# A change to a kernel

A Trainium2 kernel in raw Bass. Each change is traced through the code before it is run; then its result is given, and at the end why.

## The inputs

From the reference program:

~~~python
kernel_name = 'mk_cond_seq_d4_seqx_r4_4664d1'
~~~

The reference program's inputs, by name, type and shape:

~~~text
x: float32 [16, 256, 256]
condB_dt: float32 [16]
itok_B_0_15: int32 [16]
condB_t: float32 [16]
itok_B_34_63: int32 [16]
fside_Bx16xSxS_0: float32 [16, 16, 256, 256]
mask_Bx1xSxS_bk0: bool [16, 1, 256, 256]
L0_cond_A_grid: float32 [2, 256, 256]
L0_cond_B_grid: float32 [3, 256, 256]
L1_cond_down_W: float32 [64, 256]
L1_cond_down_b: float32 [64]
L1_cond_up_W: float32 [256, 64]
L1_cond_up_b: float32 [256]
L1_cond_expert_W: float32 [16, 64, 64]
L1_cond_expert_b: float32 [16, 64]
L1_cond_domain_emb: float32 [16, 64]
L1_cond_ln_gamma: float32 [256]
L1_cond_ln_beta: float32 [256]
L2_cond_W1: float32 [128, 512]
L2_cond_b1: float32 [512]
L2_cond_W2: float32 [512, 512]
L2_cond_b2: float32 [512]
L2_cond_Wsc: float32 [512, 256]
L2_cond_bsc: float32 [256]
L2_cond_Wsh: float32 [512, 256]
L2_cond_bsh: float32 [256]
L2_cond_gamma: float32 [256, 256]
L2_cond_beta: float32 [256, 256]
L2_cond_W_in: float32 [256, 256]
L2_cond_b_in: float32 [256]
L2_cond_W_out: float32 [256, 256]
L2_cond_b_out: float32 [256]
L3_cond_W_ada: float32 [256, 512]
L3_cond_b_ada: float32 [512]
L3_cond_Wq: float32 [256, 256]
L3_cond_bq: float32 [256]
L3_cond_Wk: float32 [256, 256]
L3_cond_bk: float32 [256]
L3_cond_Wv: float32 [256, 256]
L3_cond_bv: float32 [256]
L3_cond_Wo: float32 [256, 256]
L3_cond_bo: float32 [256]
L3_cond_W1: float32 [256, 1024]
L3_cond_b1: float32 [1024]
L3_cond_W2: float32 [1024, 256]
L3_cond_b2: float32 [256]
L3_cond_g2: float32 [256]
L3_cond_beta2: float32 [256]
~~~

## The kernel

This version passes the check below. Parts that the changes do not touch are left out, as marked.

~~~python
from contextlib import ExitStack
import numpy as np
import concourse.bass as bass
from concourse import mybir
ALU = mybir.AluOpType
ACT = mybir.ActivationFunctionType
AXX = mybir.AxisListType.X
F32 = mybir.dt.float32
BF16 = mybir.dt.bfloat16
I32 = mybir.dt.int32
U8 = mybir.dt.uint8
P = 128
B, S, D = 16, 256, 256
PAIRS = B // 2
H, DH = 16, 16
# ... lines 16 to 20 left out
NC = 8
# ... lines 22 to 27 left out
CH = 2
NCH = 2 * H // CH
RING = 4
HALO = 32
LEAD = 1
HEADS = 2 * H
Q_PART = [2, 1, 0, 1, 0, 0]
K_PART = [0, 1, 2, 0, 1, 0]
Q_PLACE = [2 - part for part in Q_PART]
STACK_RUNS = [(0, 3), (3, 2), (5, 1)]
STACK = len(Q_PART) * DH
MAGIC = 12582912.0
PI2_A = 6.28125
PI2_B = float(np.float32(np.round((2 * np.pi - PI2_A) * 2.0**21) / 2.0**21))
PI2_C = float(2 * np.pi - PI2_A - PI2_B)
# ... lines 43 to 49 stand in the diff
      "store": (51, 51), "prods_p": (1, 14), "prods": (1, 13), "diffs": (2, 15), "edges": (3, 15), "l0": (4, 17),
      "x1": (5, 18), "relu": (5, 18), "x1_turn": (6, 20), "x1T": (6, 20), "res1": (7, 29), "down": (8, 21),
      "hid": (8, 21), "expert": (9, 22), "expT": (8, 21), "up": (9, 23), "xs": (9, 23), "inv0": (11, 31),
      "x2": (10, 24), "stat0": (10, 25), "avg0": (11, 26), "var0": (11, 27), "inv1": (13, 32), "x2_turn": (12, 28),
      "aff0": (12, 28), "x2b": (13, 35), "y0": (12, 28), "w_in": (13, 29), "z": (14, 31), "avg1": (16, 32),
      "var1": (16, 32), "inv2": (16, 38), "aff1": (17, 33), "y1": (17, 33), "w_out": (19, 35), "x3": (19, 36),
# ... lines 56 to 62 stand in the diff
            "x1_turn": (3, 20), "x1T": (6, 15), "res1": (0, 21), "down": (4, 20), "hid": (6, 15), "expert": (5, 20),
            "expT": (7, 15), "up": (6, 21), "xs": (5, 19), "inv0": (1, 24), "x2": (8, 20), "stat0": (8, 21),
            "avg0": (13, 24), "var0": (9, 28), "inv1": (8, 28), "x2_turn": (14, 28), "aff0": (10, 29),
            "x2b": (4, 25), "y0": (7, 31), "w_in": (15, 29), "z": (12, 31), "avg1": (15, 33), "var1": (13, 32),
            "inv2": (11, 35), "aff1": (13, 33), "y1": (7, 33), "w_out": (18, 35), "x3": (17, 36), "inv3": (15, 39),
# ... lines 68 to 76 left out
END = 2 * SLOTS
STEPS = FB // 2
GROUP = 8
GROUPS = HEADS // GROUP
BATCHES = HEADS // BATCH
ORDER = [0, 2, 4, 6, 1, 3, 5, 7]
PR = 2
SIG = 1.702
WARM = {"begin": 50, ("w_in", 0): 8}
def wait_alone(eng, sem, value):
    eng.wait_ge(sem, value)
    eng.nop(nofuse=True)
# ... lines 89 to 91 left out
def adapter_to_attention_kernel(nc, i, out):
    with ExitStack() as keep:
        def sb(name, shape, dt=F32):
            return keep.enter_context(nc.sbuf_tensor(name, shape, dt))
        def sem(name):
            return keep.enter_context(nc.semaphore(name))
        ident = sb("ident", [P, P])
        identb = sb("identb", [P, P], BF16)
        mean_mat = sb("mean_mat", [P, P])
        half_neg = sb("half_neg", [P, 2])
        zero_eps = sb("zero_eps", [P, 2])
# ... lines 103 to 109 stand in the diff
        down_b = sb("down_b", [P, 1])
        upT = sb("upT", [P, 2, D])
        gammaT = sb("gammaT", [P, 2, S])
        betaT = sb("betaT", [P, 2, S])
        w_in = sb("w_in", [P, 2, D])
        w_out = sb("w_out", [P, 2, D])
        wq, wk, wv, wo = (sb(n, [P, 2, D]) for n in ("wq", "wk", "wv", "wo"))
        w1 = sb("w1", [P, 2, FF])
        w2 = sb("w2", [P, FB, D])
        b_in, bq, bk, g2, beta2 = (sb(n, [P, 2]) for n in ("b_in", "bq", "bk", "g2", "beta2"))
        b1 = sb("b1", [P, FB])
        b1s = sb("b1s", [P, FB])
# ... lines 122 to 127 stand in the diff
        rows_dram = nc.dram_tensor("rows_dram", [B, 2 * D], F32, kind="Internal").ap()
        eb = sb("eb", [P, B])
        dt_row = sb("dt_row", [P, B])
        sel_dram = nc.dram_tensor("sel_dram", [B, A, A], F32, kind="Internal").ap()
        part_dram = nc.dram_tensor("part_dram", [2, 2, 3, D, S], BF16, kind="Internal").ap()
        cb1, cb2 = sb("cb1", [P, 4]), sb("cb2", [P, 4])
        cb = sb("cb", [P, NC])
# ... lines 135 to 150 left out
        bufs = sb("front", [P, 2, 9, 2, D])
        p_a0, p_b0, p_b1, p_b2, p_u, p_w, X1, X3, x1 = ([bufs[:, b, n] for b in range(2)] for n in range(9))
# ... lines 153 to 158 left out
        x2T = p_a0
        yT = p_w
        zT = X1
# ... lines 162 to 176 left out
        bias = sb("bias", [P, RING, CH * 2, S])
        mask_raw = sb("mask_raw", [P, 4, S], U8)
        mask_add = sb("mask_add", [P, 4, S], BF16)
        nmax = sb("nmax", [P, HEADS, 2])
        Pr = sb("Pr", [P, PR, 2, S])
        PT = sb("PT", [P, BATCH, 2, S])
        rsum = sb("rsum", [P, GROUPS, 2, GROUP])
# ... lines 184 to 191 left out
        x5 = sb("x5", [P, 4, D])
# ... lines 193 to 213 left out
        G, SP_, TP = (keep.enter_context(nc.psum_tensor(n, [P, 2, 512], F32))
# ... lines 215 to 217 left out
        GF = [G[:, b, :].rearrange("p (c s) -> p c s", c=2) for b in range(2)]
        Ft = FP[:, :].rearrange("p (t n) -> p t n", t=2)
        SB, TB = ([x[:, b, :].rearrange("p (t n) -> p t n", t=2) for b in range(2)] for x in (SP_, TP))
        END_W1 = [TB[0], TB[1], SB[1], GF[0]]
        END_W2 = [GF[1][:, 0, :], SB[0][:, 1, :]]
        a_loaded, l0_loaded, adapter_loaded, norm_loaded, film_loaded, qkv_loaded, back_loaded = (
            sem(n) for n in ("a_loaded", "l0_loaded", "adapter_loaded", "norm_loaded",
                             "film_loaded", "qkv_loaded", "back_loaded"))
        tab_zero, const_set, idn, up_zero, id_ok, enc_ok, sin_ok, se_ok = (
            sem(n) for n in ("tab_zero", "const_set", "idn", "up_zero", "id_ok", "enc_ok", "sin_ok", "se_ok"))
# ... lines 228 to 234 stand in the diff
        h2_raw_ok, h2_tr, cond_raw_ok, cond_tr = (sem(n) for n in ("h2_raw_ok", "h2_tr", "cond_raw_ok", "cond_tr"))
        rows_tr, rows_ok, rows_stored, x4_ok = (sem(n) for n in ("rows_tr", "rows_ok", "rows_stored", "x4_ok"))
        ada_loaded = [sem(f"ada_loaded{b}") for b in range(2)]
        f_loaded, ew_loaded = ([sem(f"{n}{b}") for b in range(2)] for n in ("f_loaded", "ew_loaded"))
        mask_loaded = sem("mask_loaded")
        bias_loaded = [sem(f"bias_loaded{n}") for n in range(RING)]
        prods = sem("prods")
        l0_in, l0_mm, x1_pre, x1_ok, x1_tr, x1T_ok = (
            sem(n) for n in ("l0_in", "l0_mm", "x1_pre", "x1_ok", "x1_tr", "x1T_ok"))
        down_mm, hid_ok, exp_mm, expT_ok, up_mm, res1_ok = (
            sem(n) for n in ("down_mm", "hid_ok", "exp_mm", "expT_ok", "up_mm", "res1_ok"))
        x2_ok, x2_tr, win_mm, x2b_ok, wout_mm, xn3_ok, x3_tr, x4T_ok, V_ok = (
            sem(n) for n in ("x2_ok", "x2_tr", "win_mm", "x2b_ok", "wout_mm", "xn3_ok", "x3_tr", "x4T_ok", "V_ok"))
# ... lines 248 to 256 stand in the diff
        mask_ok, identb_ok = sem("mask_ok"), sem("identb_ok")
        score_mm, biased, prob_ok, pt_tr, pt_ok, pv_mm, ctx_ok = (
            sem(n) for n in ("score_mm", "biased", "prob_ok", "pt_tr", "pt_ok", "pv_mm", "ctx_ok"))
        ctx_tr, spread_ok, ctxT_ok, wo_mm, x5_ok, hn_ok, hn_tr, hT_ok = (
            sem(n) for n in ("ctx_tr", "spread_ok", "ctxT_ok", "wo_mm", "x5_ok", "hn_ok", "hn_tr", "hT_ok"))
        x5b_ok, w1_mm, tanh_ok, ff_ok, w2_mm, out_ok = (
            sem(n) for n in ("x5b_ok", "w1_mm", "tanh_ok", "ff_ok", "w2_mm", "out_ok"))
        done = {n: sem(f"{n}_links") for n in ("front", "back")}
# ... lines 265 to 272 left out
        def mat(name):
# ... lines 274 to 276 left out
        def bc(ap, n):
            return window(ap, 0, [[0, n], list(ap.ap[1])])
# ... lines 279 to 281 left out
        def bank(step, j, b, m=0):
            if not ends(j, b):
                return Ft
            return END_W1[m] if step == "w1" else {"ctx": GF[0], "wo": GF[1], "hn": SB[0]}[step]
        def ff_at(j, b):
            return end_ffT if ends(j, b) else ffT
        def tanh_at(j, b, m):
# ... lines 289 to 297 stand in the diff
                    if not first:
                        back(j - 1, n + SLOTS)
                    back(j, n)
# ... lines 301 to 314 stand in the diff
        def slot(step, j, b):
            return (AT_FIRST if j == 0 and step in AT_FIRST else AT_LAST if j == PAIRS - 1 and step in AT_LAST else AT)[step][b]
        def seqs(step, j, n):
            return [b for b in range(2) if slot(step, j, b) == n]
        def once(step, j, n):
            return j == 0 and AT_FIRST[step][0] == n
# ... lines 321 to 327 left out
        def lagged(j, n, lag, with_back):
            if n >= lag:
                return (j, n - lag) if n - lag < HEADS else None
            return (j - 1, n - lag + HEADS) if with_back else None
        class Links:
            def __init__(self, eng, name):
                self.eng, self.name, self.n = eng, name, 0
            def __call__(self, ins, alone=False):
                self.n += 1
                ins.then_inc(done[self.name], 1)
                if alone:
                    wait_alone(self.eng, done[self.name], self.n)
                else:
                    self.eng.wait_ge(done[self.name], self.n)
        @block.sync
        def _(sp):
# ... lines 344 to 350 left out
            def load_stacks(j, b, g):
# ... lines 352 to 354 left out
                for w, order in enumerate((Q_PLACE, K_PART)):
                    for s, count in STACK_RUNS:
                        src = part_in[w, b, order[s] * DH:(order[s] + count) * DH, mine]
# ... lines 358 to 435 left out
        def _(pool):
# ... lines 437 to 446 left out
            def front(j, n):
# ... lines 448 to 474 left out
                for b in seqs("x2b", j, n):
                    if not later(j):
                        pool.wait_ge(film_loaded, 4 * 16)
                    pool.wait_ge(x2_ok, 2 * j + b + 1)
                    nc.gpsimd.tensor_tensor(x2b[b], x2[b], bc(b_out[:, :], 2), ALU.add).then_inc(x2b_ok, 1)
# ... lines 480 to 483 left out
                for b in seqs("x4", j, n):
# ... lines 485 to 489 left out
                    nc.gpsimd.tensor_tensor(half, xn3[b], bc(ada[:, 0:D], 2), ALU.mult).then_inc(x4_ok, 1)
                    pool.wait_ge(x4_ok, 2 * (2 * j + b) + 1)
                    nc.gpsimd.tensor_tensor(half, half, bc(ada[:, D:2 * D], 2), ALU.add).then_inc(x4_ok, 1)
            def back(j, n):
                for b in seqs("ctx_spread", j, n):
                    pool.wait_ge(ctx_ok, LEAD + GROUPS * j + GROUPS // 2 * (b + 1))
# ... lines 496 to 498 left out
                    nc.gpsimd.tensor_copy(spread[:, :], window(rinv[:, 2 * b, :, :], 0, [[1, 4 * GROUP], [0, DH]])
# ... lines 500 to 503 left out
                for b in seqs("x5b", j, n):
                    if not later(j):
                        pool.wait_ge(back_loaded, 7 * 16)
# ... lines 507 to 513 stand in the diff
                if n == AT["mask"][1] and with_back:
                    next_mask(j, 1)
            nc.gpsimd.memset(ident[:, :], 0.0).then_inc(idn, 1)
# ... lines 517 to 529 stand in the diff
            def row_stats(link, src, st, m, v, v_ok):
                tiles = src.shape[1]
                for t in range(tiles):
                    ins = nc.vector.bn_stats(out=st[:, t, :], in_=src[:, t, :])
# ... lines 534 to 537 left out
                nc.vector.tensor_scalar(v, m[:, :, 1], EPS, None, ALU.add).then_inc(v_ok, 1)
# ... lines 539 to 543 left out
            def whole_stats(link, b, x):
# ... lines 545 to 549 left out
                nc.vector.scalar_tensor_tensor(out=square, in0=mean, scalar=mean, in1=square,
                                               op0=ALU.mult, op1=ALU.add).then_inc(mstat_ok[b], 1)
            def whole_var(link, b, count):
                dve.wait_ge(mstat_mm[b], count)
                nc.vector.tensor_tensor(gs[:, b, :], G[:, b, 0:2], zero_eps[:, :], ALU.add).then_inc(mstat_read[b], 1)
                dve.wait_ge(mstat_read[b], count)
                link(nc.vector.tensor_tensor(nmr[:, b:b + 1], gs[:, b, 0:1], gs[:, b, 0:1], ALU.mult))
                nc.vector.tensor_tensor(var[:, b, 0:1], gs[:, b, 1:2], nmr[:, b:b + 1], ALU.subtract).then_inc(var_ok[b], 1)
            def affine(link, dst, src, b):
                link(nc.vector.scalar_tensor_tensor(out=dst, in0=src, scalar=gs[:, b, 0:1], in1=gammaT[:, :, :],
                                                    op0=ALU.subtract, op1=ALU.mult))
                nc.vector.scalar_tensor_tensor(out=dst, in0=dst, scalar=rstd[:, b, 0:1], in1=betaT[:, :, :],
                                               op0=ALU.mult, op1=ALU.add).then_inc(affine_ok[b], 1)
            inner, left, right = slice(1, D - 1), slice(0, D - 2), slice(2, D)
            def front(j, n):
                if once("s_trig", j, n):
# ... lines 566 to 578 left out
                    src = ang
                    for part in (PI2_A, PI2_B, PI2_C):
                        link(nc.vector.scalar_tensor_tensor(out=red[:, :, :], in0=turns[:, :, :], scalar=-part,
                                                            in1=src[:, :, :], op0=ALU.mult, op1=ALU.add))
                        src = red
# ... lines 584 to 616 left out
                if once("s_h2t", j, n):
                    dve.wait_ge(h2_tr, 1)
                    for m in range(4):
                        nc.vector.tensor_scalar(h2[:, m, 0:B], FP[:, P + m * TILE:P + m * TILE + B], cb2[:, m:m + 1], None,
                                                ALU.add).then_inc(h2_ok, 1)
                if once("s_cond", j, n):
                    dve.wait_ge(cond_mm, 1)
                    nc.vector.tensor_copy(cond_raw, SP_[:, 0, 0:2 * P]).then_inc(cond_raw_ok, 1)
                if once("s_condt", j, n):
                    dve.wait_ge(cond_tr, 1)
                    for m in range(NC):
                        one = 1.0 if C_ONESC <= m < C_SHIFT3 else 0.0
# ... lines 629 to 634 stand in the diff
                    nc.vector.tensor_copy(rows[:, 0:D], SP_[0:B, 1, 0:D]).then_inc(rows_ok, 1)
                    nc.vector.tensor_tensor(rows[:, D:2 * D], SP_[0:B, 1, D:2 * D], bo[0:B, :], ALU.add).then_inc(rows_ok, 1)
                for b in seqs("prods", j, n):
# ... lines 638 to 641 left out
                    for dst, g in ((p_b0, gB0), (p_b2, gB2), (p_u, gU), (p_w, gW)):
# ... lines 643 to 662 left out
                for b in seqs("x1", j, n):
                    mine = slice(2 * b, 2 * b + 2)
                    dve.wait_ge(l0_in, 2 * j + b + 1)
                    dve.wait_ge(l0_mm, 2 * j + b + 1)
# ... lines 667 to 675 left out
                for b in seqs("x2", j, n):
                    mine = slice(2 * b, 2 * b + 2)
                    dve.wait_ge(rstd_ok[b], 4 * j + 1)
# ... lines 679 to 682 left out
                    nc.vector.tensor_tensor(x2[b], x2[b], bc(ln_b[:, :], 2), ALU.add).then_inc(x2_ok, 1)
# ... lines 684 to 686 left out
                for k in range(2):
                    if k == 1:
                        for b in seqs("z", j, n):
                            dve.wait_ge(win_mm, 2 * j + b + 1)
                            if not later(j):
                                dve.wait_ge(film_loaded, 4 * 16)
# ... lines 693 to 695 left out
                            whole_stats(link, b, zT[b])
                    for b in seqs(("var0", "var1")[k], j, n):
                        whole_var(link, b, 2 * j + k + 1)
                    for b in seqs(("aff0", "aff1")[k], j, n):
                        dve.wait_ge(rstd_ok[b], 4 * j + k + 2)
                        if k == 0:
# ... lines 702 to 707 stand in the diff
                    dve.wait_ge(x2b_ok, 2 * j + b + 1)
                    link(nc.vector.tensor_tensor(x3[b], GF[b], x2b[b], ALU.add))
                    row_stats(link, x3[b], stats[:, mine, :], mv[:, mine, :], var[:, b, :], var_ok[b])
                for b in seqs("xn3", j, n):
                    mine = slice(2 * b, 2 * b + 2)
                    dve.wait_ge(rstd_ok[b], 4 * j + 4)
# ... lines 714 to 724 left out
                for b in seqs("V", j, n):
                    dve.wait_ge(qkv_mm[2], 2 * j + b + 1)
                    if later(j):
                        dve.wait_ge(pv_mm, LEAD + (j - 1) * BATCHES + (b + 1) * BATCHES // 2)
                    else:
                        dve.wait_ge(ones_set, 1)
# ... lines 731 to 737 left out
            def back(j, n):
                for b in seqs("ctx_scale", j, n):
                    mine = slice(b * S, (b + 1) * S)
                    dve.wait_ge(ctx_tr, 2 * j + b + 1)
                    nc.vector.tensor_tensor(ctxT[:, :, mine], bank("ctx", j, b), ctxU[:, :, mine], ALU.mult).then_inc(ctxT_ok, 1)
                for b in seqs("x5", j, n):
                    half = slice(2 * b, 2 * b + 2)
                    dve.wait_ge(wo_mm, LEAD + 2 * j + b + 1)
                    dve.wait_ge(x4_ok, 2 * (2 * j + b + 1))
                    if later(j):
                        dve.wait_ge(stored[b], 16 * j)
                    nc.vector.tensor_tensor(x5[:, half, :], bank("wo", j, b), x4[:, half, :], ALU.add).then_inc(x5_ok, 1)
# ... lines 750 to 752 left out
                for b in seqs("hn", j, n):
                    half = slice(2 * b, 2 * b + 2)
                    dve.wait_ge(back_rstd_ok, 2 * j + b + 1)
                    row_norm(ff_at(j, b)[:, 0:2, :], x5[:, half, :], back_mv[:, half, :], back_rstd[:, half, 0]).then_inc(hn_ok, 1)
                for b, m in pieces("ff", j, n):
                    dve.wait_ge(tanh_ok, (2 * j + b) * STEPS + m + 1)
                    pair = ff_at(j, b)[:, 2 * m:2 * m + 2, :].rearrange("p f n -> p (f n)")
                    nc.vector.scalar_tensor_tensor(out=pair, in0=tanh_at(j, b, m), scalar=1.0, in1=pair,
                                                   op0=ALU.add, op1=ALU.mult).then_inc(ff_ok, 1)
                for b in seqs("out", j, n):
# ... lines 763 to 765 left out
                    if not ends(j, b):
                        nc.vector.tensor_tensor(half, Ft, half, ALU.add).then_inc(out_ok, 1)
                        continue
# ... lines 769 to 775 stand in the diff
                dve.nop(nofuse=True)
                for q in range(2):
                    t = bias[:, c % RING, 2 * (n % CH) + q, :]
                    nc.vector.tensor_tensor_reduce(
# ... lines 780 to 800 stand in the diff
            nc.vector.memset(etab, 0.0).then_inc(tab_zero, 1)
# ... lines 802 to 809 stand in the diff
                ins = nc.scalar.activation(dst, src, ACT.Identity, bias=b, scale=scale)
                if done_sem is not None:
                    ins.then_inc(done_sem, 1)
            def front(j, n):
                if once("s_sel", j, n):
# ... lines 815 to 818 left out
                    evac(eb[:, :], SP_[:, 1, 0:B], eb_ok)
                if once("s_h1", j, n):
                    act.wait_ge(h1_mm, 1)
                    for m in range(4):
                        nc.scalar.activation(h1[:, m, 0:B], CP[:, m * B:(m + 1) * B], ACT.Silu,
                                             bias=cb1[:, m:m + 1]).then_inc(h1_ok, 1)
                if once("s_bq", j, n):
# ... lines 826 to 831 stand in the diff
                    nc.scalar.mul(w2[:, :, :], w2[:, :, :], 0.5).then_inc(scaled, 1)
                    act.wait_ge(scaled, 3)
                for b in seqs("relu", j, n):
                    act.wait_ge(x1_pre, LEAD + 2 * j + b + 1)
# ... lines 836 to 839 left out
                for b in seqs("hid", j, n):
# ... lines 841 to 843 left out
                    nc.scalar.activation(hidT[b], GF[b][:, 0, 0:P], ACT.Gelu, bias=down_b[:, 0:1]).then_inc(hid_ok, 1)
                for b in seqs("expT", j, n):
# ... lines 846 to 848 left out
                    evac(expT[b], GF[b][:, 1, 0:P], expT_ok, b=eb[:, 2 * j + b:2 * j + b + 1])
                for k in range(2):
# ... lines 851 to 863 stand in the diff
                        evac(x4T[:, c, b * S:(b + 1) * S], GF[b][:, c, :], x4T_ok if c else None,
                             scale=cond[:, 2 * j + b, C_ONESC + c:C_ONESC + c + 1], b=cond[:, 2 * j + b, C_SHIFT3 + c:C_SHIFT3 + c + 1])
                for w in range(2):
                    for b in seqs(("qf", "kf")[w], j, n):
                        act.wait_ge(qkv_mm[w], 2 * j + b + 1)
                        for c in range(2):
                            evac(qkf[w][b][:, c, :], GF[b][:, c, :], qk_ok[w] if c else None,
                                 scale=(DH ** -0.5, 1.0)[w], b=(bq, bk)[w][:, c:c + 1])
# ... lines 872 to 876 left out
            def back(j, n):
# ... lines 878 to 882 left out
                for b, m in pieces("h1", j, n):
# ... lines 884 to 886 left out
                    for e in range(2):
                        f = 2 * m + e
                        nc.scalar.activation(tanh_at(j, b, m)[:, e * S:(e + 1) * S], bank("w1", j, b, m)[:, e, :], ACT.Tanh,
                                             bias=b1s[:, f:f + 1], scale=SIG / 2)
                    for e in range(2):
                        f = 2 * m + e
                        ins = nc.scalar.activation(ff_at(j, b)[:, f, :], bank("w1", j, b, m)[:, e, :], ACT.Identity, bias=b1[:, f:f + 1])
                    ins.then_inc(tanh_ok, 1)
# ... lines 895 to 913 stand in the diff
                act.wait_ge(pt_tr, LEAD + j * HEADS + m + 1)
                if m % BATCH == 0:
                    act.wait_ge(pv_mm, LEAD + j * BATCHES + m // BATCH)
                nc.scalar.activation(PT[:, m % BATCH, :, :].rearrange("p c q -> p (c q)"),
                                     TP[:, m % 2, :], ACT.Identity).then_inc(pt_ok, 1)
            for s in (x4T_ok, prob_ok, pt_ok):
                act.sem_inc(s, LEAD)
            for dst, src in ((tb[:, :], i["condB_t"].partition_broadcast(P)),
                             (t3i[:, :], i["itok_B_34_63"].partition_broadcast(P)), (fc[:, :], i["enc_cols"])):
                act.dma_start(dst, src).then_inc(trig_loaded, 16)
# ... lines 924 to 934 left out
            for dst, src in ((cb1[:, :], i["L2_cond_b1"]), (cW1, i["L2_cond_W1"])):
                act.dma_start(dst, src).then_inc(c1_loaded, 16)
            for dst, src, loaded in ((halfB, gB1[:, :, :], gB1_in), (halfA, gA1, gA1_in)):
                act.wait_ge(loaded, 16)
                nc.scalar.mul(dst, src, 0.5).then_inc(halves, 1)
            act.wait_ge(gB2_in, 16)
            nc.scalar.mul(gB2[:, :, :], gB2[:, :, :], 0.5).then_inc(halves, 1)
            act.wait_ge(enc_ok, 1)
            nc.scalar.activation(sn[:, :, :], red[:, :, :], ACT.Sin).then_inc(sin_ok, 1)
            for dst, name in ((gradT, "gradT"), (lapT, "lapT")):
                act.dma_start(dst[:, :, :], mat(name)).then_inc(l0_loaded, 16)
            act.wait_ge(sin_ok, 1)
            nc.scalar.activation(se[:, :, 0:B], sn[:, 1:3, :], ACT.Silu).then_inc(se_ok, 1)
            act.dma_start(downT[:, :, :], mat("downT")).then_inc(adapter_loaded, 16)
            act.wait_ge(up_zero, 2)
            for t in range(2):
                act.dma_start(upT[t * A:(t + 1) * A, t, :], i["upT"]).then_inc(adapter_loaded, 16)
# ... lines 952 to 958 stand in the diff
        def _(pe):
            def turned(dst, src):
                for t in range(2):
                    for c in range(2):
                        ins = pe.transpose(dst[:, c, t * P:(t + 1) * P], src[:, t, c * P:(c + 1) * P], ident[:, :])
                return ins
            def warm(where):
                for _ in range(WARM.get(where, 0)):
                    pe.matmul(CP[:, 0:P], mean_mat[:, :], mean_mat[:, :], start=True, stop=True)
# ... lines 968 to 979 left out
            def front(j, n):
# ... lines 981 to 987 left out
                if once("s_h2", j, n):
                    pe.wait_ge(c2_loaded, 2 * 16)
                    pe.wait_ge(h1_ok, 4)
                    for c in range(4):
                        for m in range(4):
                            ins = pe.matmul(FP[m * TILE:(m + 1) * TILE, 0:P], h1[:, c, :], cW2[:, c, m * P:(m + 1) * P],
# ... lines 994 to 1000 stand in the diff
                    pe.wait_ge(id_ok, 1)
                    for k in range(2):
# ... lines 1003 to 1028 left out
                if once("s_rows", j, n):
                    pe.wait_ge(cond_ok, NC)
                    pe.wait_ge(eb_ok, 1)
                    for m in range(4):
                        ins = pe.transpose(SP_[0:B, 1, m * P:(m + 1) * P], cond[:, :, C_ONESC + m], ident[:, :])
                    ins.then_inc(rows_tr, 1)
                for b in seqs("l0", j, n):
                    if not later(j):
# ... lines 1037 to 1057 stand in the diff
                for b in seqs("down", j, n):
                    pe.wait_ge(x1T_ok, 2 * j + b + 1)
                    if not later(j):
                        pe.wait_ge(adapter_loaded, 6 * 16)
                    for c in range(2):
                        for t in range(2):
                            ins = pe.matmul(GF[b][t * A:(t + 1) * A, 0, 0:P], downT[:, c, :],
# ... lines 1065 to 1078 left out
                for k in range(2):
                    for b in seqs(("avg0", "avg1")[k], j, n):
                        if not later(j):
                            warm((("avg0", "avg1")[k], b))
                        pe.wait_ge(mstat_ok[b], 2 * j + k + 1)
                        pe.matmul(G[:, b, 0:2], mean_mat[:, :], ms[:, b, :], start=True, stop=True).then_inc(mstat_mm[b], 1)
                    if k == 0:
                        for b in seqs("x2_turn", j, n):
                            pe.wait_ge(mstat_read[b], 2 * j + 1)
                            turned(GF[b], x2[b]).then_inc(x2_tr, 1)
                        for b in seqs("w_in", j, n):
                            if not later(j):
# ... lines 1091 to 1097 stand in the diff
                    pe.wait_ge(y_ok[b], 2 * j + 2)
                    by_token(w_out, yT[b], b).then_inc(wout_mm, 1)
                for b in seqs("x3_turn", j, n):
                    if not later(j):
                        warm(("x3_turn", b))
                    pe.wait_ge(xn3_ok, 2 * j + b + 1)
                    turned(GF[b], xn3[b]).then_inc(x3_tr, 1)
                for b in seqs("q", j, n):
                    if not later(j):
                        warm(("q", b))
                    pe.wait_ge(x4T_ok, LEAD + 2 * j + b + 1)
                    if not later(j):
                        pe.wait_ge(qkv_loaded, 7 * 16)
                    by_feature(wq, x4T[:, :, b * S:(b + 1) * S], b).then_inc(qkv_mm[0], 1)
                for b in seqs("k", j, n):
                    pe.wait_ge(qk_ok[0], 2 * j + b + 1)
                    by_feature(wk, x4T[:, :, b * S:(b + 1) * S], b).then_inc(qkv_mm[1], 1)
                for b in seqs("v", j, n):
                    pe.wait_ge(qk_ok[1], 2 * j + b + 1)
                    by_token(wv, x4T[:, :, b * S:(b + 1) * S], b).then_inc(qkv_mm[2], 1)
            def back(j, n):
                for b in seqs("ctx", j, n):
                    if not ends(j, b):
                        pe.wait_ge(out_ok, LEAD + 2 * j + b)
# ... lines 1122 to 1150 left out
                for b, piece in pieces("w2", j, n):
# ... lines 1152 to 1160 left out
                    t, part = divmod(piece, 2)
                    if piece == 0:
                        pe.wait_ge(ff_ok, (2 * j + b + 1) * STEPS)
                        if not later(j):
                            pe.wait_ge(scaled, 3)
                    for f in range(part * FB // 2, (part + 1) * FB // 2):
                        ins = pe.matmul(Ft[:, t, :], ffT[:, f, t * P:(t + 1) * P], w2[:, f, :],
# ... lines 1168 to 1174 stand in the diff
                          start=True, stop=False)
                for q in range(2):
                    ins = pe.matmul(SP_[:, h % 2, q * S:(q + 1) * S],
# ... lines 1178 to 1184 stand in the diff
                pe.wait_ge(prob_ok, LEAD + j * HEADS + m + 1)
                pe.wait_ge(pt_ok, LEAD + j * HEADS + max(m - 1, 0))
                for q in range(2):
                    for c in range(2):
# ... lines 1189 to 1195 stand in the diff
                batch, last = divmod(m, BATCH)
                if last != BATCH - 1:
                    return
                b, part = divmod(batch, BATCHES // 2)
                half, odd = divmod(part, 2)
                if not odd:
                    pe.wait_ge(ctx_ok, LEAD + j * GROUPS + 2 * b + half)
                if part == 0:
                    pe.wait_ge(V_ok, 2 * j + b + 1)
                pe.wait_ge(pt_ok, LEAD + j * HEADS + m + 1)
                for c in range(2):
                    for n in range(BATCH):
                        ins = pe.matmul(CP[n * TILE:(n + 1) * TILE, 0:S],
# ... lines 1209 to 1232 stand in the diff
           'L2_cond_W2', 'L2_cond_b2', 'L2_cond_Wsc', 'L2_cond_bsc', 'L2_cond_Wsh', 'L2_cond_bsh',
           'L2_cond_W_in', 'L2_cond_b_in', 'L2_cond_W_out', 'L2_cond_b_out', 'L3_cond_W_ada', 'L3_cond_b_ada',
# ... lines 1235 to 1284 left out
~~~

## The check

Each version is built for the chip and then run in the instruction-level simulator with its race detector on. The run must end, and the outputs must be finite and agree with the reference within bounds. A version can fail by a data race, a semaphore race, a deadlock, NaN or inf, wrong values, a read of memory that it has not written, or a refusal by the build. The simulator fills memory that was never written with NaN and refuses most reads of bytes that still belong to an earlier tile.

## Change 1, to the kernel above

~~~diff
--- before.py
+++ after.py
@@ -43,7 +43,9 @@
 (C_SCALE, C_SHIFT, C_ONESC, C_SHIFT3) = (0, 2, 4, 6)
 LAG_T, LAG_V = 2, 3
 SLOTS = HEADS
-AT = {"x4": (30, 40), "ctx_spread": (17, 39), "ctx": (20, 36), "ctx_scale": (20, 36), "wo": (21, 37), "x5": (21, 38),
+TICKS = 4
+HEAD_AT = {"scores": 0, "turn_p": 0, "times_v": 0, "finish_ctx": 0, "bias_and_max": 0, "copy_pt": 0, "exps": 0, "masks": 0}
+AT = {"gate0": (12, 28), "gate1": (17, 33), "x4": (30, 40), "ctx_spread": (17, 39), "ctx": (20, 36), "ctx_scale": (20, 36), "wo": (21, 37), "x5": (21, 38),
       "inv5": (30, 40), "hn": (22, 39), "hn_turn": (24, 40), "hT": (23, 40), "x5b": (31, 51),
       "w1": ((25, 26, 28, 29), (41, 42, 43, 45)), "h1": ((25, 26, 28, 29), (41, 42, 43, 45)),
       "ff": ((26, 28, 29, 30), (42, 43, 45, 46)), "w2": ((31, 33, 33, 34), (47, 48, 49, 51)), "out": (35, 51),
@@ -56,7 +58,7 @@
       "inv3": (27, 39), "xn3": (20, 37), "x3_turn": (21, 37), "x4T": (22, 37), "q": (24, 39), "qf": (23, 39),
       "q_split": (25, 40), "q_out": (25, 42), "k": (25, 40), "kf": (25, 40), "k_split": (26, 41), "k_out": (26, 41),
       "v": (28, 45), "V": (29, 46), "mask": (20, 2)}
-AT_FIRST = {"s_trig": (1, 1), "s_onehot": (2, 2), "s_grid": (1, 1), "s_h1": (2, 2), "s_h2": (4, 4), "s_h2t": (5, 5),
+AT_FIRST = {"s_gate": (9, 9), "gate0": (10, 31), "gate1": (13, 33), "s_trig": (1, 1), "s_onehot": (2, 2), "s_grid": (1, 1), "s_h1": (2, 2), "s_h2": (4, 4), "s_h2t": (5, 5),
             "s_sel": (2, 2), "s_cond": (8, 8), "s_condt": (10, 10), "s_mask": (18, 18), "s_rows": (15, 15),
             "x4": (32, 43), "s_fill": (1, 1), "s_bq": (16, 16), "s_w2": (34, 34), "prods_p": (0, 11),
             "prods": (2, 4), "diffs": (2, 12), "edges": (2, 13), "l0": (2, 18), "x1": (3, 17), "relu": (3, 14),
@@ -103,7 +105,6 @@
         gradT = sb("gradT", [P, 2, S])
         lapT = sb("lapT", [P, 2, S])
         gA0, gB0, gB1, gB2, gU, gW = (sb(n, [P, 2, D]) for n in ("gA0", "gB0", "gB1", "gB2h", "gU", "gW"))
-        zeros = sb("zeros", [1, P], BF16)
         edge1 = sb("edge1", [P, 2, 8])
         edge3 = sb("edge3", [P, 2, 8])
         downT = sb("downT", [P, 2, A])
@@ -122,6 +123,7 @@
         up_b, ln_g, ln_b, b_out, bv, bo, b2 = (
             sb(n, [P, D]) for n in ("up_b", "ln_g", "ln_b", "b_out", "bv", "bo", "b2"))
         cond = sb("cond", [P, B, NC])
+        cond_half = sb("cond_half", [P, B, C_ONESC])
         ada = sb("ada", [P, 2 * D])
         x4 = sb("x4", [P, 4, D])
         x4_flat = x4[:, :, :].rearrange("p c n -> p (c n)")
@@ -228,7 +230,7 @@
         h1_mm, h1_ok, h2_mm, h2_ok, cond_mm, cond_ok, eb_mm, eb_ok, sel_mm, sel_ok, sel_stored = (
             sem(n) for n in ("h1_mm", "h1_ok", "h2_mm", "h2_ok", "cond_mm", "cond_ok", "eb_mm", "eb_ok", "sel_mm",
                              "sel_ok", "sel_stored"))
-        scaled, ones_set = sem("scaled"), sem("ones_set")
+        scaled, ones_set, halved = sem("scaled"), sem("ones_set"), sem("halved")
         gA0_in, gB0_in, gB1_in, gA1_in, gB2_in = (sem(f"{n}_in") for n in ("gA0", "gB0", "gB1", "gA1", "gB2"))
         small_loaded, trig_loaded, c1_loaded, c2_loaded, c3_loaded, pad_set, halves = (
             sem(n) for n in ("small_loaded", "trig_loaded", "c1_loaded", "c2_loaded", "c3_loaded", "pad_set", "halves"))
@@ -248,9 +250,10 @@
         qkv_mm = [sem(f"{n}_mm") for n in "qkv"]
         qk_ok = [sem(f"{n}_ok") for n in "qk"]
         split_ok = [sem(f"{n}_split") for n in "qk"]
-        mstat_ok, mstat_mm, mstat_read, affine_ok, y_ok, var_ok, rstd_ok, stored = (
+        half_ok = sem("half_ok")
+        mstat_ok, mstat_mm, mstat_read, affine_ok, gate_ok, y_ok, var_ok, rstd_ok, stored = (
             [sem(f"{n}{b}") for b in range(2)]
-            for n in ("mstat_ok", "mstat_mm", "mstat_read", "affine_ok", "y_ok", "var_ok", "rstd_ok", "stored"))
+            for n in ("mstat_ok", "mstat_mm", "mstat_read", "affine_ok", "gate_ok", "y_ok", "var_ok", "rstd_ok", "stored"))
         back_var_ok, back_rstd_ok = sem("back_var_ok"), sem("back_rstd_ok")
         part_written = [sem(f"part_written{b}") for b in range(2)]
         stack_loaded = [sem(f"stack_loaded{n}") for n in range(4)]
@@ -289,9 +292,15 @@
             if not ends(j, b):
                 return tanh[:, :]
             return bias[:, m % RING, 0:2, :].rearrange("p q k -> p (q k)")
-        def run(eng, head, front, back):
+        def ticks(count):
+            return [n / TICKS for n in range(count * TICKS)]
+        def run(eng, heads, front, back):
+            def head(j, n, with_back):
+                for name, part in heads.items():
+                    if n % 1 == HEAD_AT[name]:
+                        part(j, int(n), with_back)
             def turn(j, first=False, second=False, last=False):
-                for n in range(SLOTS):
+                for n in ticks(SLOTS):
                     head(j, n, not first)
                     if not first and not second:
                         back(j - 2, n + 2 * SLOTS)
@@ -301,14 +310,14 @@
                     front(j, n + SLOTS)
                     if not last:
                         front(j + 1, n)
-            for n in range(SLOTS):
+            for n in ticks(SLOTS):
                 front(0, n)
             turn(0, first=True)
             turn(1, second=True)
             for j in range(2, PAIRS - 1):
                 turn(j)
             turn(PAIRS - 1, last=True)
-            for n in range(END):
+            for n in ticks(END):
                 head(PAIRS - 1, n + HEADS, True)
                 back(PAIRS - 2, n + 2 * SLOTS)
                 back(PAIRS - 1, n + SLOTS)
@@ -507,7 +516,7 @@
                     pool.wait_ge(hn_ok, 2 * j + b + 1)
                     half = slice(2 * b, 2 * b + 2)
                     nc.gpsimd.tensor_tensor(x5b[:, half, :], x5[:, half, :], bc(b2[:, :], 2), ALU.add).then_inc(x5b_ok, 1)
-            def head(j, n, with_back):
+            def masks(j, n, with_back):
                 last = j == PAIRS - 1
                 if n == AT["mask"][0] and not last and n < SLOTS:
                     next_mask(j + 1, 0)
@@ -517,13 +526,12 @@
             pool.wait_ge(idn, 1)
             nc.gpsimd.affine_select(out=ident[:, :], in_=ident[:, :], compare_op=ALU.not_equal, fill=1.0,
                                     base=0, pattern=[[-1, P]], channel_multiplier=1).then_inc(const_set, 1)
-            nc.gpsimd.memset(zeros[:, :], 0.0).then_inc(const_set, 1)
             nc.gpsimd.memset(mean_mat[:, :], 1.0 / P).then_inc(const_set, 1)
             nc.gpsimd.memset(half_neg[:, :], -0.5).then_inc(const_set, 1)
             nc.gpsimd.memset(zero_eps[:, 0:1], 0.0).then_inc(const_set, 1)
             nc.gpsimd.memset(zero_eps[:, 1:2], EPS).then_inc(const_set, 1)
-            pool.wait_ge(const_set, 6)
-            run(pool, head, front, back)
+            pool.wait_ge(const_set, 5)
+            run(pool, {"masks": masks}, front, back)
         @block.vector
         def _(dve):
             link, link_b = Links(dve, "front"), Links(dve, "back")
@@ -629,6 +637,8 @@
                         at = 2 * P + m % 2 * P + m // 2 * TILE
                         nc.vector.tensor_scalar(cond[:, :, m], SP_[:, 0, at:at + B], cb[:, m:m + 1], one,
                                                 ALU.add, ALU.add).then_inc(cond_ok, 1)
+                    dve.wait_ge(cond_ok, NC)
+                    nc.vector.tensor_scalar(cond_half[:, :, :], cond[:, :, 0:C_ONESC], 0.5, None, ALU.mult).then_inc(half_ok, 1)
                 if once("s_rows", j, n):
                     dve.wait_ge(rows_tr, 1)
                     dve.wait_ge(qkv_loaded, 7 * 16)
@@ -702,6 +712,10 @@
                             dve.wait_ge(x2_tr, 2 * j + b + 1)
                         dst = (x2T, zT)[k][b]
                         affine(link, dst, GF[b] if k == 0 else dst, b)
+                    for b in seqs(("gate0", "gate1")[k], j, n):
+                        dve.wait_ge(gate_ok[b], 2 * j + k + 1)
+                        nc.vector.scalar_tensor_tensor(out=yT[b], in0=yT[b], scalar=1.0, in1=(x2T, zT)[k][b],
+                                                       op0=ALU.add, op1=ALU.mult).then_inc(y_ok[b], 1)
                 for b in seqs("x3", j, n):
                     mine = slice(2 * b, 2 * b + 2)
                     dve.wait_ge(wout_mm, 2 * j + b + 1)
@@ -769,7 +783,9 @@
                     for t in range(2):
                         ins = nc.vector.tensor_tensor(half[:, t, :], END_W2[t], half[:, t, :], ALU.add)
                     ins.then_inc(out_ok, 1)
-            def bias_and_max(j, n):
+            def bias_and_max(j, n, with_back):
+                if n >= HEADS:
+                    return
                 c = n // CH
                 dve.wait_ge(bias_loaded[c % RING], (j * (NCH // RING) + c // RING + 1) * 16 * CH)
                 dve.wait_ge(score_mm, j * HEADS + n + 1)
@@ -780,21 +796,19 @@
                         out=t, in0=SP_[:, n % 2, q * S:(q + 1) * S],
                         in1=t, scale=-1.0, scalar=BIG,
                         op0=ALU.add, op1=ALU.min, accum_out=nmax[:, n, q:q + 1]).then_inc(biased, 1)
-            def finish_ctx(j, g):
+            def finish_group(j, g):
                 b, half = divmod(g, 2)
                 dve.wait_ge(pv_mm, LEAD + j * BATCHES + 2 * (g + 1))
                 if half == 0 and later(j):
                     dve.wait_ge(spread_ok, 2 * (j - 1) + b + 1)
                 nc.vector.reciprocal(rinv[:, g, :, :], rsum[:, g, :, :])
                 nc.vector.tensor_copy(ctxU[:, half, b * S:(b + 1) * S], CP[:, 0:S]).then_inc(ctx_ok, 1)
-            def head(j, n, with_back):
+            def finish_ctx(j, n, with_back):
                 if n % GROUP == LAG_V and (n > LAG_V or with_back) and n <= HEADS + LAG_V:
                     if n > LAG_V:
-                        finish_ctx(j, n // GROUP - 1)
+                        finish_group(j, n // GROUP - 1)
                     else:
-                        finish_ctx(j - 1, GROUPS - 1)
-                if n < HEADS:
-                    bias_and_max(j, n)
+                        finish_group(j - 1, GROUPS - 1)
             for s in (x1_pre, biased, ctx_ok, out_ok):
                 dve.sem_inc(s, LEAD)
             nc.vector.memset(x4_flat, 0.0).then_inc(pad_set, 1)
@@ -802,8 +816,8 @@
             dve.wait_ge(pad_set, 1)
             for t in range(2):
                 nc.vector.memset(upT[t * A:(t + 1) * A, 1 - t, :], 0.0).then_inc(up_zero, 1)
-            dve.wait_ge(const_set, 6)
-            run(dve, head, front, back)
+            dve.wait_ge(const_set, 5)
+            run(dve, {"finish_ctx": finish_ctx, "bias_and_max": bias_and_max}, front, back)
         @block.scalar
         def _(act):
             def evac(dst, src, done_sem, scale=1.0, b=0.0):
@@ -826,6 +840,10 @@
                     act.wait_ge(qkv_loaded, 7 * 16)
                     nc.scalar.mul(bq[:, :], bq[:, :], DH ** -0.5).then_inc(scaled, 1)
                     act.wait_ge(scaled, 1)
+                if once("s_gate", j, n):
+                    act.wait_ge(film_loaded, 4 * 16)
+                    for w in (w_in, w_out):
+                        nc.scalar.mul(w[:, :, :], w[:, :, :], 0.5).then_inc(halved, 1)
                 if once("s_w2", j, n):
                     act.wait_ge(back_loaded, 7 * 16)
                     nc.scalar.mul(b1s[:, :], b1[:, :], SIG / 2).then_inc(scaled, 1)
@@ -851,13 +869,14 @@
                     for b in seqs(("y0", "y1")[k], j, n):
                         act.wait_ge(affine_ok[b], 2 * j + k + 1)
                         if not later(j) and k == 0:
-                            act.wait_ge(cond_ok, NC)
+                            act.wait_ge(half_ok, 1)
                         src = (x2T, zT)[k][b]
-                        for c in range(2):
-                            ins = nc.scalar.activation(yT[b][:, c, :], src[:, c, :], ACT.Silu,
-                                                       bias=cond[:, 2 * j + b, C_SHIFT + c:C_SHIFT + c + 1],
-                                                       scale=cond[:, 2 * j + b, C_SCALE + c:C_SCALE + c + 1])
-                        ins.then_inc(y_ok[b], 1)
+                        for dst, fn, of in ((yT[b], ACT.Tanh, cond_half), (src, ACT.Identity, cond)):
+                            for c in range(2):
+                                ins = nc.scalar.activation(dst[:, c, :], src[:, c, :], fn,
+                                                           bias=of[:, 2 * j + b, C_SHIFT + c:C_SHIFT + c + 1],
+                                                           scale=of[:, 2 * j + b, C_SCALE + c:C_SCALE + c + 1])
+                        ins.then_inc(gate_ok[b], 1)
                 for b in seqs("x4T", j, n):
                     act.wait_ge(x3_tr, 2 * j + b + 1)
                     for c in range(2):
@@ -895,19 +914,20 @@
                 for b in seqs("store", j, n):
                     act.wait_ge(out_ok, LEAD + 2 * j + b + 1)
                     act.dma_start(x_out[j, :, 2 * b:2 * b + 2, :], x5b[:, 2 * b:2 * b + 2, :]).then_inc(stored[b], 16)
-            def head(j, n, with_back):
-                copy_pt(lagged(j, n, LAG_T, with_back))
-                if n < HEADS:
-                    g, h = n // GROUP, ORDER[n % GROUP]
-                    if with_back or n >= PR:
-                        act.wait_ge(pt_tr, LEAD + j * HEADS + n - PR + 1)
-                    for q in range(2):
-                        act.wait_ge(biased, LEAD + j * 2 * HEADS + 2 * n + q + 1)
-                        ins = nc.scalar.activation(Pr[:, n % PR, q, :], bias[:, n // CH % RING, 2 * (n % CH) + q, :],
-                                                   ACT.Exp, bias=nmax[:, n, q:q + 1], scale=-1.0,
-                                                   accum_out=rsum[:, g, q, h:h + 1])
-                    ins.then_inc(prob_ok, 1)
-            def copy_pt(which):
+            def exps(j, n, with_back):
+                if n >= HEADS:
+                    return
+                g, h = n // GROUP, ORDER[n % GROUP]
+                if with_back or n >= PR:
+                    act.wait_ge(pt_tr, LEAD + j * HEADS + n - PR + 1)
+                for q in range(2):
+                    act.wait_ge(biased, LEAD + j * 2 * HEADS + 2 * n + q + 1)
+                    ins = nc.scalar.activation(Pr[:, n % PR, q, :], bias[:, n // CH % RING, 2 * (n % CH) + q, :],
+                                               ACT.Exp, bias=nmax[:, n, q:q + 1], scale=-1.0,
+                                               accum_out=rsum[:, g, q, h:h + 1])
+                ins.then_inc(prob_ok, 1)
+            def copy_pt(j, n, with_back):
+                which = lagged(j, n, LAG_T, with_back)
                 if which is None:
                     return
                 j, m = which
@@ -952,7 +972,7 @@
                 act.dma_start(down_b[t * A:(t + 1) * A, :], i["L1_cond_down_b"].rearrange("(a o) -> a o", o=1)
                               ).then_inc(adapter_loaded, 16)
             act.dma_start(up_b[:, :], i["L1_cond_up_b"].partition_broadcast(P)).then_inc(adapter_loaded, 16)
-            run(act, head, front, back)
+            run(act, {"copy_pt": copy_pt, "exps": exps}, front, back)
             for b in range(2):
                 act.wait_ge(stored[b], 16 * PAIRS)
         @block.tensor
@@ -994,7 +1014,7 @@
                                             start=(c == 0), stop=(c == 3))
                     ins.then_inc(h2_mm, 1)
                 if once("s_h2t", j, n):
-                    pe.wait_ge(const_set, 6)
+                    pe.wait_ge(const_set, 5)
                     pe.wait_ge(h2_raw_ok, 1)
                     pe.transpose(FP[:, P:2 * P], h2_raw, ident[:, :]).then_inc(h2_tr, 1)
                 if once("s_sel", j, n):
@@ -1037,21 +1057,20 @@
                         warm(("l0", b))
                     if not later(j):
                         pe.wait_ge(l0_loaded, 2 * 16)
-                        pe.wait_ge(const_set, 6)
+                        pe.wait_ge(const_set, 5)
                     pe.wait_ge(l0_in, 2 * j + b + 1)
                     if later(j):
                         pe.wait_ge(V_ok, 2 * (j - 1) + b + 1)
-                    pe.matmul(GF[b], zeros[:, :], bc(zeros[:, :], 2 * S // P), start=True, stop=False)
+                    for m, mat, x in ((0, gradT, X1), (0, lapT, p_b0), (1, gradT, X1)):
+                        pe.matmul(GF[b][:, m, :], mat[:, m, m * P:(m + 1) * P], x[b][:, m, :],
+                                  start=(m == 0 and mat is gradT), stop=False)
                     for mat, x in ((gradT, X1), (lapT, p_b0)):
                         for m in range(2):
                             near, far = (slice(P - HALO, P), slice(0, HALO))[::1 - 2 * m]
                             pe.matmul(GF[b][near, m, :], mat[far, 1 - m, m * P + near.start:m * P + near.stop],
                                       x[b][far, 1 - m, :], start=False, stop=False)
-                    for m in range(2):
-                        for mat, x in ((gradT, X1), (lapT, p_b0)):
-                            ins = pe.matmul(GF[b][:, m, :], mat[:, m, m * P:(m + 1) * P], x[b][:, m, :],
-                                            start=False, stop=(m == 1 and mat is lapT))
-                    ins.then_inc(l0_mm, 1)
+                    pe.matmul(GF[b][:, 1, :], lapT[:, 1, P:2 * P], p_b0[b][:, 1, :],
+                              start=False, stop=True).then_inc(l0_mm, 1)
                 for b in seqs("x1_turn", j, n):
                     pe.wait_ge(x1_ok, 2 * j + b + 1)
                     turned(GF[b], x1[b]).then_inc(x1_tr, 1)
@@ -1091,7 +1110,7 @@
                                 warm(("w_in", b))
                             pe.wait_ge(y_ok[b], 2 * j + 1)
                             if not later(j):
-                                pe.wait_ge(film_loaded, 4 * 16)
+                                pe.wait_ge(halved, 2)
                             by_feature(w_in, yT[b], b).then_inc(win_mm, 1)
                 for b in seqs("w_out", j, n):
                     pe.wait_ge(mstat_read[b], 2 * j + 2)
@@ -1168,7 +1187,16 @@
                                         start=(f == 0), stop=(f == FB - 1))
                     if piece == 3:
                         ins.then_inc(w2_mm, 1)
-            def scores(j, h):
+            def scores(j, h, with_back):
+                if j == 0 and h == 0:
+                    pe.wait_ge(identb_ok, 1)
+                    warm("scores")
+                if h in (0, H):
+                    pe.wait_ge(mask_ok, 2 * j + h // H + 1)
+                if h >= HEADS:
+                    return
+                if h % GROUP == 0:
+                    pe.wait_ge(stack_loaded[h // GROUP], (j + 1) * 16 * 2 * len(STACK_RUNS))
                 b, hh = head_at(h)
                 pe.wait_ge(biased, LEAD + j * 2 * HEADS + 2 * max(h - 1, 0))
                 pe.matmul(SP_[:, h % 2, :], identb[:, :], mask_add[:, 2 * b:2 * b + 2, :].rearrange("p q k -> p (q k)"),
@@ -1178,7 +1206,8 @@
                                     stacks[0][:, b, hh, q * P:(q + 1) * P],
                                     stacks[1][:, b, hh, :], start=False, stop=(q == 1))
                 ins.then_inc(score_mm, 1)
-            def turn_p(which):
+            def turn_p(j, n, with_back):
+                which = lagged(j, n, LAG_T, with_back)
                 if which is None:
                     return
                 j, m = which
@@ -1189,7 +1218,8 @@
                         ins = pe.transpose(TP[:, m % 2, c * S + q * P:c * S + (q + 1) * P],
                                            Pr[:, m % PR, q, c * P:(c + 1) * P], ident[:, :])
                 ins.then_inc(pt_tr, 1)
-            def times_v(which):
+            def times_v(j, n, with_back):
+                which = lagged(j, n, LAG_V, with_back)
                 if which is None:
                     return
                 j, m = which
@@ -1209,24 +1239,11 @@
                                         V[:, 2 * b + c, half * BATCH + n, odd * DH:odd * DH + TILE], PT[:, n, c, :],
                                         start=(odd + c == 0), stop=(odd + c == 2))
                 ins.then_inc(pv_mm, 1)
-            def head(j, n, with_back):
-                if j == 0 and n == 0:
-                    pe.wait_ge(identb_ok, 1)
-                if j == 0 and n == 0:
-                    warm("scores")
-                if n in (0, H):
-                    pe.wait_ge(mask_ok, 2 * j + n // H + 1)
-                if n < HEADS and n % GROUP == 0:
-                    pe.wait_ge(stack_loaded[n // GROUP], (j + 1) * 16 * 2 * len(STACK_RUNS))
-                if n < HEADS:
-                    scores(j, n)
-                turn_p(lagged(j, n, LAG_T, with_back))
-                times_v(lagged(j, n, LAG_V, with_back))
             for s in (pv_mm, pt_tr, wo_mm):
                 pe.sem_inc(s, LEAD)
-            pe.wait_ge(const_set, 6)
+            pe.wait_ge(const_set, 5)
             warm("begin")
-            run(pe, head, front, back)
+            run(pe, {"scores": scores, "turn_p": turn_p, "times_v": times_v}, front, back)
 _DIRECT = ['x', 'condB_dt', 'itok_B_0_15', 'condB_t', 'itok_B_34_63', 'fside_Bx16xSxS_0', 'mask_Bx1xSxS_bk0',
            'L0_cond_A_grid', 'L0_cond_B_grid', 'L1_cond_down_b', 'L1_cond_up_b', 'L1_cond_expert_b',
            'L1_cond_domain_emb', 'L1_cond_ln_gamma', 'L1_cond_ln_beta', 'L2_cond_W1', 'L2_cond_b1',
~~~

### Trace

1. The hunks in order.
- `TICKS = 4` and `HEAD_AT` (all zeros) are added. `AT` gains `gate0` (12, 28) and `gate1` (17, 33). `AT_FIRST` gains `s_gate` (9, 9), `gate0` (10, 31) and `gate1` (13, 33).
- SBUF `zeros` goes and `cond_half` [P, B, 4] comes. The new semaphores are `halved`, `half_ok` and `gate_ok[b]`.
- `run` steps in quarter slots and takes a dict of head parts. On each engine the heads are split into named functions.
- Pool drops one `const_set` increment, and all waits go from 6 to 5.
- DVE writes `cond_half` in `s_condt`, gains the gate products into `yT[b]`, and moves the `y_ok[b]` increment there.
- ACT gains `s_gate`, which halves `w_in` and `w_out` in place. Its Silu becomes Tanh into `yT[b]` plus Identity in place on `x2T`/`zT`, with `gate_ok[b]`.
- On PE, `l0` opens its bank with a real matmul. The first `w_in` waits `halved` >= 2 in place of `film_loaded`. The head is split into `scores`, `turn_p` and `times_v`.

2. Quarter ticks: can a fractional n run something twice or never? `head` fires only when `n % 1 == HEAD_AT[name]`, which is 0 for every name, and passes `int(n)`. `front` and `back` compare integer slots with n, and 7.0 == 7 holds while 7.25 matches nothing. `once` also compares by equality, so each event fires once. `ticks(32)` runs 0, 0.25, ..., 31.75, and whole values are exact in binary.

3. Head order. PE keeps scores, turn_p, times_v from dict order; DVE keeps finish_ctx before bias_and_max; ACT keeps copy_pt before exps. The `h in (0, H)` mask wait stays ahead of the `h >= HEADS` return, and the `stack_loaded` wait still precedes the score matmuls. The order of wait and work is the old one.

4. `const_set`: the affine_select, `mean_mat`, `half_neg` and two `zero_eps` memsets each give one increment, 5 in all. The waits at 5 in the diff match this. No printed line still reads `zeros`.

5. `l0` bits. Does the missing zero matmul leave columns that accumulate stale data? The first matmul is m=0 `gradT` with start=True on columns 0-255. The Trainium skill's PSUM page states that such a start clears the bits of the whole 2 KiB bank on the quadrants written, here all four. The m=0 `lapT` then adds. The m=1 `gradT` on columns 256-511 finds clear bits, so it overwrites and sets them. The four halo matmuls and the last m=1 `lapT` add. Every column gets each term once, so the sum is sound.

6. Gate arithmetic. With u = scale*src + shift, Tanh with `cond_half` gives tanh(u/2) and Identity with `cond` gives u. DVE forms (tanh + 1)*u, which is twice silu(u), and the halved `w_in` and `w_out` cancel the 2. `cond_half` covers columns 0-3, which are the scale and shift columns. It is written after `dve.wait_ge(cond_ok, NC)`, and ACT waits `half_ok` >= 1. The operands are SBUF tensors with scalars that DVE and ACT accept. The values agree.

7. In-place Identity on `src`: DVE reads it only after `gate_ok[b]`, attached to the last Identity. Tanh on each half comes a whole instruction earlier in ACT's strict FIFO queue. How the detector treats that write after read is not printed, and the verdict need not rest on it.

8. Steady-state blocking. At slot 12 DVE does `aff0`, then waits `gate_ok[0]`. ACT does `y0` at slot 12, waiting only for `affine_ok`. ACT's `exps` for slot 12 needs `biased`, which DVE's head issued before its front. At slots 28, 17 and 33 the gate and y steps share a slot in the same way. No cycle shows there.

9. First pair, where slots come from `AT_FIRST`: `"y0": (7, 31)`, `"y1": (7, 33)`, `"s_gate": (9, 9)`, `"w_in": (15, 29)`, `"z": (12, 31)`, `"aff1": (13, 33)`. Does ACT reach slot 9 before anything it waits for needs slot 9? At `front(0, 7)` the loop `for k in range(2)` runs `y0` for b=0 and, in the same call, `y1` for b=0.

10. k=0 at slot 7: `act.wait_ge(affine_ok[b], 2 * j + k + 1)` asks `affine_ok[0]` >= 1. DVE gives it in `aff0` at slot 10, after `s_condt` at slot 10 and PE's `x2_turn` at slot 14. None of the printed lines in that part need `halved`. ACT then issues Tanh and Identity, `gate_ok[0]` becomes 1, and DVE's `gate0` at slot 10 raises `y_ok[0]` to 1.

11. k=1, still slot 7 on ACT: the wait is `affine_ok[0]` >= 2. Its second increment is `affine` in `aff1` at DVE slot 13. Before that DVE's stream holds `z` for b=0 at slot 12, with `dve.wait_ge(win_mm, 2 * j + b + 1)`, that is 1.

12. `win_mm` reaches 1 only through PE's `w_in` for b=0 at slot 15. For j = 0 it now executes `pe.wait_ge(halved, 2)` before the matmul. `halved` is incremented only in `once("s_gate", j, n)` on ACT, which is true at n = 9, after the slot 7 calls in ACT's stream.

13. So ACT at slot 7 waits for DVE `aff1`, DVE waits for PE `w_in`, PE waits for ACT `s_gate` at slot 9, and ACT cannot pass slot 7. Does another path open it? `y1` takes its slot from `AT_FIRST` for j = 0 through `slot`, and for b=0 that is 7. The old wait there was `film_loaded`, fed by DMA, so ACT blocking at slot 7 did no harm. Now the wait depends on ACT itself. A wait on an engine's stream holds all later instructions of that stream, so the cycle closes on every schedule.

14. Remaining: PE's `w_out` has no wait on `halved`, but it follows the waited `w_in` in PE order. The DVE and Pool `film_loaded` waits for `b_in` and `b_out` are kept.

15. Weighing: PSUM bits, constants, values and slot stepping close. The cycle ACT `y1` (slot 7) -> DVE `z`/`aff1` -> PE `w_in` -> ACT `s_gate` (slot 9) is met in the first pair regardless of timing, before any output is stored. The forecast is a hang in the first pair.

Verdict before the run: it deadlocks (chance of passing: 4 in 100).

### Result

The version deadlocked.

~~~text
DeadlockException: Deadlock detected!
simulate(): machine quiescent with 35 timeline(s) still parked — deadlock:
  core 0 I-101: parked on SemWait { wait: SyncWait { sync_type: semaphore, id: 146, ant_name: Some("rows_ok"), wait_mode: sem_ge_imm, wait_value: Some(2), wait_reg: None }, receive_overhead_ns: 0 }
  core 0 I-1031: parked on SemWait { wait: SyncWait { sync_type: semaphore, id: 202, ant_name: Some("var_ok0"), wait_mode: sem_ge_imm, wait_value: Some(3), wait_reg: None }, receive_overhead_ns: 35 }
  core 0 I-1724: parked on SemWait { wait: SyncWait { sync_type: semaphore, id: 175, ant_name: Some("win_mm"), wait_mode: sem_ge_imm, wait_value: Some(1), wait_reg: None }, receive_overhead_ns: 11 }
  core 0 I-5542: parked on SemWait { wait: SyncWait { sync_type: semaphore, id: 196, ant_name: Some("affine_ok0"), wait_mode: sem_ge_imm, wait_value: Some(2), wait_reg: None }, receive_overhead_ns: 8 }
[cut]
~~~

## Trying a fix

Steps 9 to 13 of the trace found this fault. `affine_ok0` >= 2 is the wait of ACT's `y1` in slot 7, and `win_mm` >= 1 that of DVE's `z`. `var_ok0` >= 3 and likely `rows_ok` >= 2 starve behind DVE. The repair must put `s_gate` ahead of `y1` in ACT's stream.

~~~diff
--- before.py
+++ after.py
@@ -59,5 +59,5 @@
       "q_split": (25, 40), "q_out": (25, 42), "k": (25, 40), "kf": (25, 40), "k_split": (26, 41), "k_out": (26, 41),
       "v": (28, 45), "V": (29, 46), "mask": (20, 2)}
-AT_FIRST = {"s_gate": (9, 9), "gate0": (10, 31), "gate1": (13, 33), "s_trig": (1, 1), "s_onehot": (2, 2), "s_grid": (1, 1), "s_h1": (2, 2), "s_h2": (4, 4), "s_h2t": (5, 5),
+AT_FIRST = {"s_gate": (7, 7), "gate0": (10, 31), "gate1": (13, 33), "s_trig": (1, 1), "s_onehot": (2, 2), "s_grid": (1, 1), "s_h1": (2, 2), "s_h2": (4, 4), "s_h2t": (5, 5),
             "s_sel": (2, 2), "s_cond": (8, 8), "s_condt": (10, 10), "s_mask": (18, 18), "s_rows": (15, 15),
             "x4": (32, 43), "s_fill": (1, 1), "s_bq": (16, 16), "s_w2": (34, 34), "prods_p": (0, 11),
~~~

In slot 7 the text of ACT's `front` puts `s_gate` before the `y0`/`y1` loop, so `halved` reaches 2 before ACT parks on `affine_ok[0]`. Its only wait is `film_loaded`, whose DMAs likely need nothing from ACT after slot 6. The main risk is a hidden cycle for b=1: PE's `w_in` at slot 29 now needs DVE's `gate0` at slot 31, and DVE may meet a left-out slot before it that needs PE. The in-place Identity is a smaller risk. Chance of passing: 82 in 100.

The patched version passed the check.

The run confirms that slot 7 removes the loop and that the b=1 cycle feared in the forecast does not arise in the simulator; the patched version was not run on a chip. The patch cures the fault and keeps the whole change. ACT's `expT` for b=0, also in slot 7, now stands behind `film_loaded` and both halvings. That the film DMAs need nothing later from ACT was a guess at left-out lines; the pass bears it out, since otherwise ACT would have stayed parked in `s_gate`.

## Why change 1 failed

The deciding rule is that each engine's stream runs in order, and a wait holds what follows. It comes from how the engines synchronise: separate instruction streams, ordered against each other by semaphores only. Before the change, PE's first `w_in` waited for DMA increments of `film_loaded`. The lines that issue those DMAs are left out, but they cannot have needed ACT to get past `y1`: the version before the change passed with `y1` in the same slot.

A chip would hang too, since the same semaphore waits form the loop; the Trainium skill's page on debugging hangs names unsatisfiable waits as a usual cause.

The trace in hindsight. The forecast of the trace was right. Steps 11 to 13 decided it, and they hold. PE's link of the loop rests on the code.

The doubt left open in step 7, the Identity written in place over `src` after Tanh, is settled for the simulator only: the patched version keeps those lines and passes. The deciding steps rest on printed lines, except that step 12 takes `later(0)` to be false, and the definition of `later` is left out.

To carry over. When a wait on a DMA semaphore is replaced by a wait on work of a compute engine, place that work in its engine's stream by slot and source order. Check that no earlier wait in that stream depends, directly or through other engines, on what the waiting engine does after its new wait, in the first-pair slot table as well as the steady one.
